# A change to a kernel

A Trainium2 kernel in raw Bass. Each change is traced through the code before it is run; then its result is given, and at the end why.

## The inputs

The reference program's inputs, by name, type and shape:

~~~text
x: float32 [6250, 256]
src: int32 [200000]
dst: int32 [200000]
L0_gnn_W_P_w: float32 [256, 128]
L0_gnn_W_P_b: float32 [128]
L0_gnn_W_pos: float32 [1, 128]
L0_gnn_q1: float32 [128, 128]
L0_gnn_k1: float32 [128, 128]
L0_gnn_v1: float32 [128, 128]
L0_gnn_ln1_s: float32 [128]
L0_gnn_ln1_b: float32 [128]
L0_gnn_q2: float32 [128, 128]
L0_gnn_k2: float32 [128, 128]
L0_gnn_v2: float32 [128, 128]
L0_gnn_ln2_s: float32 [128]
L0_gnn_ln2_b: float32 [128]
L0_gnn_inv_w: float32 [128, 256]
L0_gnn_inv_b: float32 [256]
L0_mix_w_norm1: float32 [256]
L0_mix_w_qkv: float32 [256, 768]
L0_mix_w_out: float32 [256, 256]
L0_mix_b_out: float32 [256]
L0_mix_w_norm2: float32 [256]
L0_ffn_W_gat: float32 [256, 16]
L0_ffn_att_src: float32 [4, 4]
L0_ffn_att_dst: float32 [4, 4]
L0_ffn_b_gat: float32 [16]
L0_ffn_ln_gamma: float32 [16]
L0_ffn_ln_beta: float32 [16]
L0_ffn_W1: float32 [4, 256, 512]
L0_ffn_b1: float32 [4, 512]
L0_ffn_W2: float32 [4, 512, 256]
L0_ffn_b2: float32 [4, 256]
L0_ffn_edge_index: int32 [2, 131072]
~~~

## The kernel

This version passes the check below. Parts that the changes do not touch are left out, as marked.

~~~python
import math
from contextlib import ExitStack, contextmanager
import numpy as np
import concourse.bass as bass
from concourse import mybir
ALU = mybir.AluOpType
ACT = mybir.ActivationFunctionType
AX = mybir.AxisListType.X
AXY = mybir.AxisListType.XY
F32 = mybir.dt.float32
BF16 = mybir.dt.bfloat16
F16 = mybir.dt.float16
I32 = mybir.dt.int32
LANES = 128
PAIR = 2
NODE_TILE = 125
WIDTH = 20
BLOCK = 2 * WIDTH
BUCKETS = 50
RUN = 16
SPANS = 3
SLOTS_F = SPANS * RUN
OWN = 8192
# ... lines 24 to 27 left out
class Chain:
    def __init__(self, eng, sem):
        self.eng, self.sem, self.n = eng, sem, 0
# ... lines 31 to 41 left out
class Graph:
    def __init__(self, nc, name, key, other, edges, parts, nodes):
        self.name, self.key, self.other = name, key, other
        self.parts, self.full = parts, edges // parts
        self.rest = edges - parts * self.full
        self.cols = self.full + (self.rest > 0)
        self.tiles, self.nodes = nodes // NODE_TILE, nodes
        assert self.tiles == BUCKETS
        self.blocks = -(-self.cols // BLOCK)
        self.groups = 2 * self.blocks
        self.width = self.blocks * BLOCK
        self.room = RUN - 1 + PAIR * LANES - 1
        bound = (edges + self.tiles * self.room) // (PAIR * LANES)
        self.pairs = bound + bound % 2
        self.edge_tiles = PAIR * self.pairs
        self.chunks = -(-(self.edge_tiles + SLOTS_F) // LANES)
        self.table = nc.dram_tensor(f"{name}_table", [LANES * LANES * self.chunks], F32, kind="Internal").ap()
        self.loc_rows = nc.dram_tensor(f"{name}_loc_rows", [LANES * LANES * self.chunks], BF16, kind="Internal").ap()
        self.pair_tile = nc.dram_tensor(f"{name}_pair_tile", [self.pairs], I32, kind="Internal").ap()
        self.bases = nc.dram_tensor(f"{name}_bases", [self.groups, 2, BUCKETS * WIDTH], F16, kind="Internal").ap()
# ... lines 62 to 70 left out
NODES = 6250
BLANK_STEP = 15
def constants(nc, ctx):
    def sb(name, shape, dt=F32):
        return ctx.enter_context(nc.sbuf_tensor(name, shape, dt))
# ... lines 76 to 116 left out
def sort_constants(nc, st, kept, pairs, graphs):
    def sb(name, shape, dt=F32):
        return kept.enter_context(nc.sbuf_tensor(f"sort_{name}", shape, dt, side="right"))
# ... lines 120 to 122 left out
    s.low_no = sb("low_no", [LANES, LANES, BLOCK], F16)
# ... lines 124 to 130 left out
    s.prev, s.same, s.before = (sb(n, [LANES, GROUPS]) for n in ("prev", "same", "before"))
# ... lines 132 to 173 left out
def sort_edges(nc, c, s, g):
    p, n, blocks = g.parts, g.groups, g.blocks
    rows = SPANS * LANES
    with ExitStack() as st:
        def sb(name, shape, dt=F32):
            return st.enter_context(nc.sbuf_tensor(f"{g.name}_{name}", shape, dt))
# ... lines 180 to 204 left out
        place_i, low_i, span_i, slot_i = (sb(x, [p, 2, BLOCK], I32) for x in ("place_i", "low_i", "span_i", "slot_i"))
        low, slot = sb("low", [p, 2, BLOCK], F16), sb("slot", [p, 2, BLOCK], F16)
        hot_low = sb("hot_low", [p, 2, LANES, BLOCK], F16)
        hot_slot = sb("hot_slot", [p, SLOTS_F, BLOCK], F16)
        moves = sb("moves", [p, 2, 2, SLOTS_F, BLOCK], F16)
        records = sb("records", [LANES, 2, SLOTS_F])
# ... lines 211 to 213 left out
        base_in = st.enter_context(semaphores(nc, [f"{g.name}_base_in{h}" for h in range(2)]))
# ... lines 215 to 218 left out
        def _(sp):
# ... lines 220 to 225 left out
            sp.dma_start(g.table.rearrange("(p q l) -> p q l", p=LANES, l=LANES),
                         s.zeros[:].unsqueeze(1).broadcast_to([LANES, g.chunks, LANES])).then_inc(m["cleared"], 16)
# ... lines 228 to 237 left out
            for k in range(blocks):
                wait(sp, m["ranked"], 2 * (k - 1))
                sp.dma_start(hot[p:p + 2, k % 2].rearrange("d g b w -> d g (b w)"),
                             g.bases[2 * k:2 * k + 2].rearrange("g d n -> d g n"))\
                    .then_inc(base_in[k % 2], 16)
# ... lines 243 to 245 left out
        def one_hot(dve, k, done):
            wait(dve, m["counted"] if done == k else m["ranked"], k - 1 if done == k else 2 * (k - 1))
            dve.tensor_tensor(hot[0:p, k % 2], s.bucket_no[0:p].unsqueeze(1).broadcast_to([p, 2, BUCKETS, WIDTH]),
                              bucket[:, 2 * k:2 * k + 2].unsqueeze(2).broadcast_to([p, 2, BUCKETS, WIDTH]),
                              ALU.is_equal).then_inc(m["one_hots"], 1)
        @block.vector
        def _(dve):
# ... lines 253 to 344 left out
            for i in range(blocks + 3):
                j, q = i % 2, (i - 1) % 2
                if i < blocks:
                    for h in range(2):
                        dve.wait_ge(m["ranked"], 2 * i + h + 1)
                        ranks = ps_rank[h][0:p].rearrange("p (a x) -> p a x", a=2)[:, :, 0:HALF * WIDTH]
                        dve.tensor_reduce(place_i[:, j, h * WIDTH:(h + 1) * WIDTH],
                                          ranks.rearrange("p a (b w) -> p w a b", w=WIDTH), AXY, ALU.max)\
                            .then_inc(m["reduced"], 1)
                    dve.wait_ge(m["reduced"], 2 * i + 2)
                    wait(dve, m["low16"], i - 1)
                    dve.tensor_scalar(low_i[:, j], place_i[:, j], 4, LANES - 1, ALU.arith_shift_right, ALU.bitwise_and)\
                        .then_inc(m["low"], 1)
# ... lines 358 to 360 left out
                    dve.scalar_tensor_tensor(out=slot_i[:, j], in0=place_i[:, j], scalar=RUN - 1, in1=span_i[:, j],
                                             op0=ALU.bitwise_and, op1=ALU.bitwise_or).then_inc(m["slot"], 1)
                if 0 <= i - 1 < blocks:
                    wait(dve, m["permuted"], i - 2)
# ... lines 365 to 371 left out
                if 0 <= i - 3 < blocks:
                    k = i - 3
                    dve.wait_ge(m["permuted"], k + 1)
                    wait(dve, moved, 16 * SPANS * (k - 1))
                    dve.tensor_reduce(records[:, k % 2], ps_perm[k % 2][:, 0:2 * SLOTS_F]
                                      .rearrange("r (d f) -> r f d", d=2), AX, ALU.add).then_inc(m["records"], 1)
# ... lines 378 to 384 left out
        def _(act):
            for k in range(blocks):
                act.wait_ge(m["low"], k + 1)
                wait(act, m["hot"], k - 1)
                act.copy(low[:, k % 2], low_i[:, k % 2]).then_inc(m["low16"], 1)
                act.wait_ge(m["slot"], k + 1)
                act.copy(slot[:, k % 2], slot_i[:, k % 2]).then_inc(m["slot16"], 1)
        @block.tensor
        def _(pe):
# ... lines 394 to 423 left out
            def permute(k):
                pe.wait_ge(m["hot"], k + 1)
                wait(pe, m["records"], k - 1)
# ... lines 427 to 429 left out
                ins.then_inc(m["permuted"], 1)
            for k in range(blocks):
                pe.wait_ge(m["one_hots"], blocks + k + 1)
                pe.wait_ge(base_in[k % 2], 16 * (k // 2 + 1))
                for h in range(2):
                    wait(pe, m["reduced"], 2 * (k - 1) + h + 1)
# ... lines 436 to 439 left out
                    ins.then_inc(m["ranked"], 1)
# ... lines 441 to 445 left out
        def _(pool):
# ... lines 447 to 449 left out
            for k in range(blocks):
                pool.wait_ge(m["records"], k + 1)
                wait(pool, moved, 16 * SPANS * k)
                for a in range(SPANS):
                    at_row = k * SPANS + a
                    pool.indirect_dma_start(flat, bass.IndirectOffsetOnAxis(ap=dest_sb[:, at_row:at_row + 1], axis=0),
                                            records[:, k % 2, a * RUN:(a + 1) * RUN], None).then_inc(moved, 16)
# ... lines 457 to 465 left out
def unpack(nc, st, c, g, also=None, loc_type=BF16, sign=1.0):
# ... lines 467 to 522 left out
def wait(eng, sem, value):
    if not isinstance(value, int) or value > 0:
        eng.wait_ge(sem, value)
def pipeline(eng, total, slots, parts):
    lags = [lag for lag, _ in parts]
    def step(round_, offset):
        for lag, part in parts:
            n = offset + lag
            if isinstance(round_, int) and not 0 <= round_ * slots + n < total:
                continue
            part(round_ * slots + n, round_ + n // slots, n % slots)
# ... lines 534 to 542 left out
def edge_steps(eng, total, parts, beside=None, last=0):
    lags = [lag for lag, _ in parts]
    for n in range(-max(lags), max(total - min(lags), last)):
# ... lines 546 to 549 left out
        if beside is not None:
            beside(n)
# ... lines 552 to 558 left out
class TileNumbers:
    def __init__(self, nc, eng, tile_of, g):
        self.nc, self.eng, self.tile_of, self.g = nc, eng, tile_of, g
        self.held = {}
        self.load(0)
    def load(self, first):
# ... lines 565 to 567 left out
        _, values = self.nc.values_load_multi_w_load_instructions(
            self.tile_of[0:1, first:first + count], engines=[self.eng.engine], min_val=0, max_val=self.g.tiles - 1,
            skip_runtime_bounds_check_because="the sort writes numbers of node tiles")
# ... lines 571 to 574 left out
def load_local(sp, g, local, sems, used, beside=None, last=0):
# ... lines 576 to 580 left out
    edge_steps(sp, g.edge_tiles // GROUP, [(0, part)], beside, last)
# ... lines 582 to 593 left out
D = HEADS * HEAD
SUMS = D + HEADS
def attend(nc, c, name, g, qs, kv, acc, beside):
    with ExitStack() as st:
        def sb(n, shape, dt=F32):
            return st.enter_context(nc.sbuf_tensor(f"{name}_{n}", shape, dt))
# ... lines 600 to 609 left out
        tile_of = sb("tile_of", [1, g.pairs], I32)
        ps_q, ps_sum = psum("ps_q"), psum("ps_sum")
        ps_dve = st.enter_context(nc.psum_tensor(f"{name}_ps_dve", [LANES, 512], F32))
        weights = ps_dve[:, LANES:LANES + GROUP * HEADS].rearrange("p (e h) -> p e h", e=GROUP)
        m = sem_set(nc, st, name, ["tiles_in", "gaps", "one_hots", "near_hots", "q_ready", "prods",
                                   "dots", "clips", "exps", "exps_out", "weighted", "summed", "added"])
        m["gathered"] = c.gathered[name]
        m["local_in"] = st.enter_context(semaphores(nc, [f"{name}_local_in{j}" for j in range(SLOTS)]))
        total = g.edge_tiles // GROUP
        side = beside(st)
        block = st.enter_context(nc.Block())
        per = GROUP // PAIR
        @block.sync
        def _(sp):
            sp.dma_start(tile_of[:], g.pair_tile.rearrange("(a n) -> a n", a=1)).then_inc(m["tiles_in"], 16)
            side.sync(sp)
            load_local(sp, g, local, m, m["near_hots"], lambda n: side.load(sp, n), side.last)
            side.finish(sp)
        @block.gpsimd
        def _(pool):
            gather_rows(pool, g, lambda j, e: kv_e[:, j, e, :], kv, m["gathered"], used=m["weighted"])
        @block.tensor
        def _(pe):
            pe.wait_ge(m["tiles_in"], 16)
            numbers = TileNumbers(nc, pe, tile_of, g)
            def fetch_q(k, r, j):
                pe.wait_ge(m["near_hots"], k + 1)
                wait(pe, m["prods"], k - 1)
                for p in range(per):
                    t = numbers.of(k * per + p)
                    for e in range(PAIR * p, PAIR * (p + 1)):
                        ins = pe.matmul(ps_q[j % 2][:, e * D:(e + 1) * D], hot_t[:, j % 2, e * LANES:(e + 1) * LANES],
                                        at(qs, t), start=True, stop=True)
# ... lines 643 to 655 left out
            edge_steps(pe, total, [(-2, add_up), (1, fetch_q)], lambda n: side.tensor(pe, n), side.last)
        @block.scalar
        def _(act):
# ... lines 659 to 673 left out
            edge_steps(act, total, [(1, one_hot), (0, exps), (2, gaps)], lambda n: side.scalar(act, n), side.last)
        @block.vector
        def _(dve):
# ... lines 677 to 685 left out
            def near_hot(k, r, j):
                dve.wait_ge(m["local_in"][j], (r + 1) * 16)
                wait(dve, m["q_ready"], k - 1)
                dve.tensor_scalar(hot_t[:, j % 2, :], local[0:NODE_TILE, j], c.lane_no[0:NODE_TILE, :], None, ALU.is_equal)\
# ... lines 690 to 717 left out
GIN = 256
KC = GIN // LANES
# ... lines 720 to 729 left out
class Keys:
    def __init__(self, nc, c, ins, st, tiles, x_turned, ratio, key_values, key_sums, wkv, zeros, ps_kv, ps_sum):
        def sb(n, shape):
            return st.enter_context(nc.sbuf_tensor(f"keys_{n}", shape, F32))
        self.c, self.ins, self.tiles, self.x_turned, self.ratio = c, ins, tiles, x_turned, ratio
        self.key_values, self.key_sums = key_values, key_sums
        self.wkv, self.w1 = wkv.rearrange("p (c n) -> p c n", c=KC), sb("w1", [LANES, KC])
        self.xT = sb("xT", [LANES, 2, KC, NODE_TILE])
        self.k_raw, self.k_exp, self.k = (sb(n, [NODE_TILE, GIN]) for n in ("k_raw", "k_exp", "k"))
        self.v = sb("v", [NODE_TILE, 2, KC, LANES + 1])
        self.ps_kv, self.zeros, self.ps_sums = ps_kv, zeros, ps_sum[:, 0:KC * (LANES + 1)]
        self.ps_sum = [ps_sum[:, ch * (LANES + 1):(ch + 1) * (LANES + 1)] for ch in range(KC)]
        self.m = sem_set(nc, st, "keys", ["w_in", "w_ready", "kv_ps", "k_copied", "v_copied", "k_min", "k_exped",
                                          "k_ready", "summed", "values"])
        self.x_in = st.enter_context(semaphores(nc, [f"keys_x_in{h}" for h in range(2)]))
        self.last = KEYS_PACE * (tiles - 1) + 11
# ... lines 746 to 749 left out
        m, ins = self.m, self.ins
# ... lines 751 to 809 left out
    def scalar(self, act, n):
        m = self.m
        t = self.tile_at(n, 4)
        if t is not None:
            act.wait_ge(m["kv_ps"], t + 1)
            wait(act, m["k_ready"], t)
            act.activation(self.k_raw[:], self.ps_kv[0:NODE_TILE, 0:GIN], ACT.Identity, scale=at2(self.ratio, t))\
                .then_inc(m["k_copied"], 1)
            wait(act, m["summed"], t - 1)
            act.activation(self.v[:, t % 2, :, 0:LANES],
                           self.ps_kv[0:NODE_TILE, GIN:2 * GIN].rearrange("p (c n) -> p c n", c=KC), ACT.Identity,
                           scale=at2(self.ratio, t)).then_inc(m["v_copied"], 1)
# ... lines 822 to 826 left out
class Placed:
    def __init__(self, nc, c, st, g):
        self.g, self.blocks, self.first, self.moved = g, g.blocks, SCATTER_FIRST, c.moved[g.name]
        self.dest = st.enter_context(nc.sbuf_tensor("placed_dest", [LANES, g.blocks * SPANS], I32))
        self.late = st.enter_context(nc.sbuf_tensor("placed_late", [LANES, g.blocks - SCATTER_FIRST, SLOTS_F], F32))
        self.early = None
    def records(self, k):
        return self.early[:, k] if k < self.first else self.late[:, k - self.first]
    def scatter(self, pool, begin, end):
        flat = self.g.table.rearrange("(n e) -> n e", e=1)
        for k in range(begin, end):
            wait(pool, self.moved, 16 * SPANS * k)
            for a in range(SPANS):
                at_row = k * SPANS + a
                pool.indirect_dma_start(flat, bass.IndirectOffsetOnAxis(ap=self.dest[:, at_row:at_row + 1], axis=0),
                                        self.records(k)[:, a * RUN:(a + 1) * RUN], None).then_inc(self.moved, 16)
    def scattered(self, pool, end):
        pool.wait_ge(self.moved, 16 * SPANS * end)
class Steps:
    def __init__(self, eng, sem):
        self.eng, self.sem, self.n = eng, sem, 0
    def __call__(self, ins):
        ins.then_inc(self.sem, 1)
        self.n = self.n + 1
    def wait(self):
        wait(self.eng, self.sem, self.n)
PREP, COUNT, COUNT_GAP, MID, LOOP, LOOP_PACE, ROUNDS = 6, 15, 30, 75, 158, 9, 4
PART = BLOCK // ROUNDS
PASTS, DESTS = 5, 14
class LateSort:
    def __init__(self, nc, c, st, s, g, arena, placed, banks):
        self.nc, self.c, self.s, self.g, self.placed = nc, c, s, g, placed
        self.ps_rank, self.ps = banks[0:2], banks[2]
        p, n, blocks = g.parts, g.groups, g.blocks
        here = 0
        def sb(lanes, shape, dt, at=None):
            nonlocal here
            size = 2 if dt == F16 else 4
            count = math.prod(shape)
            begin = here if at is None else at
            words = -(-count * size // 4)
            if at is None:
                here = here + words
            assert begin + words <= arena.shape[1]
            flat = arena[0:lanes, begin:begin + words]
            flat = (flat if dt == F32 else flat.bitcast(dt))[:, 0:count]
            if len(shape) == 2:
                return flat.rearrange("p (a b) -> p a b", b=shape[1])
            if len(shape) == 3:
                return flat.rearrange("p (a b c) -> p a b c", b=shape[1], c=shape[2])
            return flat
        self.bucket = sb(p, [2 * blocks, WIDTH], F16)
        self.digits = sb(p, [2, blocks, BLOCK], F16)
        self.hot = sb(LANES, [2, BUCKETS, WIDTH], F16)
        self.base16 = sb(n, [2, BUCKETS * WIDTH], F16)
# ... lines 882 to 888 stand in the diff
        shared = here
        placed.early = sb(LANES, [placed.first, SLOTS_F], F32)
        self.hot_low = sb(p, [LANES, BLOCK], F16)
        self.hot_slot = sb(p, [SLOTS_F, BLOCK], F16)
        self.moves = sb(p, [2, SLOTS_F * BLOCK], F16).rearrange("p d (f w) -> p d f w", w=BLOCK)
        here = shared
        self.key, self.other, self.bucket_i, self.record, self.part_i = (sb(p, [g.cols], I32) for _ in range(5))
# ... lines 896 to 898 left out
        self.base_i, self.base_d = (sb(n, [BUCKETS, WIDTH], I32) for _ in range(2))
        self.group_sum, self.shift, self.rows_f, self.tiles_f = (sb(n, [BUCKETS], F32) for _ in range(4))
        self.rows_i, self.tiles_i = (sb(n, [BUCKETS], I32) for _ in range(2))
        self.row0, self.tile0, self.dest = (sb(n, [small], F32) for _ in range(3))
        self.dest_i, self.dest_d = (sb(n, [small], I32) for _ in range(2))
        self.dest_f, self.dest_step = (sb(n, [2, small], F32) for _ in range(2))
        self.past = sb(small, [blocks, SPANS * LANES], F16, at=shared)
# ... lines 906 to 912 stand in the diff
        return k if late == 0 and 0 <= k < self.g.blocks else None
    def count_at(self, n, offset):
        h, i = divmod(n - COUNT - offset, COUNT_GAP)
        return (h, i) if 0 <= h < 2 and i < self.g.blocks else None
    def sync(self, sp):
        m, g = self.m, self.g
        for to, edges in ((self.key, g.key), (self.other, g.other)):
            deal(sp, to[:, 0:g.full], edges[0:g.parts * g.full].rearrange("(p n) -> p n", p=g.parts), m["lists_in"])
        sp.dma_start(g.table.rearrange("(p q l) -> p q l", p=LANES, l=LANES),
                     self.s.zeros[:].unsqueeze(1).broadcast_to([LANES, g.chunks, LANES])).then_inc(m["cleared"], 16)
        words = BLANK_STEP * g.source.shape[1]
        pieces = 2 * BLANK_STEP
        sp.dma_start(g.source[NODES:NODES + BLANK_STEP * LANES].rearrange("(p k) d -> p (k d)", p=LANES)
                     .rearrange("p (q l) -> p q l", q=pieces),
                     self.s.zeros[:, 0:words // pieces].unsqueeze(1).broadcast_to([LANES, pieces, words // pieces]))\
            .then_inc(m["cleared"], 16)
    def load(self, sp, n):
# ... lines 930 to 943 left out
        if k is not None:
            if k == 0:
                sp.wait_ge(m["bases_out"], 16)
            wait(sp, m["ranked"], ROUNDS * k)
            sp.dma_start(self.hot[g.parts:g.parts + 2].rearrange("d g b w -> d g (b w)"),
                         g.bases[2 * k:2 * k + 2].rearrange("g d n -> d g n")).then_inc(m["base_in"], 16)
# ... lines 950 to 952 left out
    def prepare(self, dve, n):
        m, g, step = self.m, self.g, self.steps
# ... lines 955 to 973 left out
        if n == PREP + 3:
            step.wait()
            step(dve.tensor_scalar(self.part_i, self.other, float(g.nodes - 1), float(OWN), ALU.min, ALU.add))
# ... lines 977 to 995 left out
        m, p, step = self.m, self.g.parts, self.steps
# ... lines 997 to 1013 left out
    def middle(self, dve, n):
        m, g, step = self.m, self.g, self.steps
# ... lines 1016 to 1113 left out
        if n == MID + 41:
            dve.wait_ge(m["dests"], 1)
            dests = self.ps[:, 0:at_half].rearrange("r (k a d) -> r d k a", a=SPANS, d=2)
            step(dve.tensor_tensor(self.low_dest, dests[:, 1],
                                   self.s.row_start[:].unsqueeze(1).broadcast_to([LANES, g.blocks, SPANS]), ALU.add))
            step.wait()
            dve.scalar_tensor_tensor(out=self.placed.dest[:].rearrange("r (k a) -> r k a", a=SPANS), in0=dests[:, 0],
# ... lines 1121 to 1128 left out
    def one_hot(self, dve, k, h):
        p = self.g.parts
        dve.tensor_tensor(self.hot[0:p, h], self.s.low_no[0:p, 0:BUCKETS, 0:WIDTH],
                          self.bucket[:, 2 * k + h].unsqueeze(1).broadcast_to([p, BUCKETS, WIDTH]), ALU.is_equal)\
            .then_inc(self.m["hots"], 1)
    def loop(self, dve, n):
        m, g, step = self.m, self.g, self.steps
        p = g.parts
        k = self.block_at(n, -1)
        if k is not None:
            if k == 0:
                dve.wait_ge(m["counted"], 2 * g.blocks)
            wait(dve, m["ranked"], ROUNDS * k - 2)
            self.one_hot(dve, k, 0)
        k = self.block_at(n, 2)
        if k is not None:
            wait(dve, m["ranked"], ROUNDS * k)
            self.one_hot(dve, k, 1)
        for r in range(ROUNDS):
            k = self.block_at(n, 3 + r)
            if k is not None:
                dve.wait_ge(m["ranked"], ROUNDS * k + r + 1)
                wait(dve, m["slot"], k)
                dve.tensor_reduce(self.place_i[:, r * PART:(r + 1) * PART],
                                  self.ps_rank[r % 2][0:p, 0:BUCKETS * PART].rearrange("p (b w) -> p w b", w=PART),
                                  AX, ALU.max).then_inc(m["reduced"], 1)
        k = self.block_at(n, 7)
        if k is not None:
            dve.wait_ge(m["reduced"], ROUNDS * (k + 1))
            wait(dve, m["spread"], 4 * k)
            dve.tensor_scalar(self.low_i, self.place_i, 4, LANES - 1, ALU.arith_shift_right, ALU.bitwise_and)\
                .then_inc(m["low"], 1)
            step(dve.tensor_scalar(self.span_i, self.place_i, 11, 4, ALU.arith_shift_right, ALU.logical_shift_left))
            step.wait()
            dve.scalar_tensor_tensor(out=self.slot_i, in0=self.place_i, scalar=RUN - 1, in1=self.span_i,
                                     op0=ALU.bitwise_and, op1=ALU.bitwise_or).then_inc(m["slot"], 1)
        for half in range(2):
            k = self.block_at(n, 9 + half)
            if k is not None:
                dve.wait_ge(m["low"], k + 1)
                wait(dve, m["permuted"], k)
                rows = slice(half * LANES // 2, (half + 1) * LANES // 2)
                dve.tensor_tensor(self.hot_low[:, rows], self.s.low_no[0:p, rows],
                                  self.low_i.unsqueeze(1).broadcast_to([p, LANES // 2, BLOCK]), ALU.is_equal)\
                    .then_inc(m["spread"], 1)
# ... lines 1174 to 1185 stand in the diff
        k = self.block_at(n, 18)
        if k is not None:
            dve.wait_ge(m["permuted"], k + 1)
            dve.tensor_reduce(self.placed.records(k), self.ps[:, 0:2 * SLOTS_F].rearrange("r (d f) -> r f d", d=2), AX,
                              ALU.add).then_inc(m["records"], 1)
    def vector(self, dve, n):
# ... lines 1192 to 1198 left out
        if n == self.last - 1:
            dve.wait_ge(self.m["records"], self.g.blocks)
            dve.wait_ge(self.m["dest_ready"], 1)
    def tensor(self, pe, n):
# ... lines 1203 to 1240 left out
            pe.matmul(self.ps[0:1, 0:half], s.ones16[0:BUCKETS, :], self.past_tile[:, half:], start=True, stop=True)\
                .then_inc(m["owners"], 1)
        for r in range(ROUNDS):
            k = self.block_at(n, 2 + r)
            if k is not None:
                h, w = divmod(r * PART, WIDTH)
                if k + r == 0:
# ... lines 1248 to 1253 stand in the diff
                    .then_inc(m["ranked"], 1)
        for q in range(4):
            k = self.block_at(n, 14 + q)
            if k is not None:
                if q == 0:
                    pe.wait_ge(m["spread"], 4 * (k + 1))
                    wait(pe, m["records"], k)
                    if k == 0:
                        pe.wait_ge(m["tile_ready"], 2)
                for w in range(q * BLOCK // 4, (q + 1) * BLOCK // 4):
                    ins = pe.matmul(self.ps[:, 0:2 * SLOTS_F], self.hot_low[:, :, w], self.moves[:, :, :, w],
                                    start=w == 0, stop=w == BLOCK - 1)
                if q == 3:
                    ins.then_inc(m["permuted"], 1)
class KeysAndSort:
    def __init__(self, nc, c, ins, st, tiles, x_turned, ratio, key_values, key_sums, marks, g, arena, placed):
        banks = [st.enter_context(nc.psum_tensor(f"late_ps{i}", [LANES, 512], F32)) for i in range(3)]
        free = arena.shape[1] - 2 * KC * GIN
        self.keys = Keys(nc, c, ins, st, tiles, x_turned, ratio, key_values, key_sums, arena[:, free:], marks.zeros,
                         banks[0], banks[1])
        self.sort = LateSort(nc, c, st, marks, g, arena[:, 0:free], placed, banks)
        self.sort.banks_free = self.keys.m["values"]
        self.last = self.sort.last
    def sync(self, sp):
        self.sort.sync(sp)
        self.keys.sync(sp)
    def load(self, sp, n):
        self.keys.load(sp, n)
        self.sort.load(sp, n)
    def finish(self, sp):
        self.sort.finish(sp)
    def vector(self, dve, n):
        self.keys.vector(dve, n)
        self.sort.vector(dve, n)
    def tensor(self, pe, n):
        self.keys.tensor(pe, n)
        self.sort.tensor(pe, n)
    def scalar(self, act, n):
        self.keys.scalar(act, n)
class Mix:
    def __init__(self, nc, c, ins, st, X, x_in, mean, rstd, mean_rstd, mix_rstd, key_values, key_sums):
        def sb(n, shape, dt=F32):
            return st.enter_context(nc.sbuf_tensor(f"mix_{n}", shape, dt))
        def psum(n):
            return st.enter_context(nc.psum_tensor(f"mix_{n}", [LANES, 512], F32))
        self.c, self.ins, self.X, self.tiles, self.two = c, ins, X, X.shape[1], KC * NODE_TILE
        self.mean, self.rstd, self.mean_rstd, self.mix_rstd = mean, rstd, mean_rstd, mix_rstd
        self.key_values, self.key_sums, self.x_in = key_values, key_sums, x_in
        self.wq, self.wo = sb("wq", [LANES, KC, GIN]), sb("wo", [LANES, KC, GIN])
        self.w1 = sb("w1", [LANES, KC])
        self.b, self.w2 = sb("b", [1, GIN]), sb("w2", [NODE_TILE, GIN])
        self.xr = sb("xr", [NODE_TILE, GIN])
        self.xT = sb("xT", [LANES, KC, NODE_TILE])
        self.q_raw, self.q, self.den, self.o = (sb(n, [LANES, self.two]) for n in ("q_raw", "q", "den", "o"))
        self.H = sb("H", [NODE_TILE, MIX_RING, GIN])
        self.square, self.scaled = self.xr, sb("scaled", [NODE_TILE, GIN])
        self.shift = sb("shift", [NODE_TILE, GIN])
        self.ms = sb("ms", [NODE_TILE, self.tiles])
        turned_q, self.ps_o, self.ps_h = (psum(n) for n in ("ps_t_q", "ps_o", "ps_h"))
        self.ps_t, self.ps_q = turned_q[:, 0:self.two], turned_q[:, self.two:2 * self.two]
        self.m = sem_set(nc, st, "mix", ["w_in", "w_ready", "normed", "turned", "turned_sb", "q_ps", "q_copied",
                                         "q_min", "q_exped", "q_ready", "o_ps", "den", "inverse", "o_ready", "h_ps",
                                         "h_base", "h_out", "squared", "stepped", "shifted", "ms", "root", "roots", "scaled",
                                         "finished"])
        self.last = MIX_PACE * (self.tiles - 1) + 21 + MIX_BATCH
# ... lines 1319 to 1325 left out
        m, ins = self.m, self.ins
# ... lines 1327 to 1505 left out
def enter(nc, c, ins, x_in, X, E, qs, kv, acc, mean, rstd, mean_rstd, mix_rstd, ratio, x_turned):
    tiles = X.shape[1]
    chunks = tiles // CHUNK
    early = CHUNK + 4
    with ExitStack() as st:
        def sb(n, shape, dt=F32):
            return st.enter_context(nc.sbuf_tensor(f"enter_{n}", shape, dt))
# ... lines 1513 to 1558 left out
        def _(pool):
            pool.memset(acc[:], 0.0).then_inc(m["cleared"], 1)
            pool.wait_ge(m["cleared"], 1)
        @block.vector
        def _(dve):
# ... lines 1564 to 1580 left out
            def deviation(t):
# ... lines 1582 to 1585 left out
                dve.tensor_tensor(ratio[:, a], ratio[:, a], var[:, a], ALU.mult).then_inc(m["ms_ready"], 1)
            def scales(t):
# ... lines 1588 to 1592 left out
                dve.tensor_tensor(mix_rstd[:, a], ratio[:, a], rstd[:, a], ALU.mult).then_inc(m["scales"], 1)
# ... lines 1594 to 1653 left out
        def _(act):
# ... lines 1655 to 1669 left out
            def copy_kv(t, h):
                act.wait_ge(m["qkv"], t + 1)
                act.copy(qs[:, t], ps_p[0:NODE_TILE, 0:D]).then_inc(m["q_copied"], 1)
# ... lines 1673 to 1691 left out
class Norm:
    def __init__(self, nc, c, name, st, acc, E, scale, shift):
        def sb(n, shape):
            return st.enter_context(nc.sbuf_tensor(f"{name}_{n}", shape, F32))
        self.c, self.acc, self.E, self.scale, self.shift = c, acc, E, scale, shift
        self.s, self.b = sb("s", [NODE_TILE, D]), sb("b", [NODE_TILE, D])
        self.mean, self.var = sb("mean", [NODE_TILE, E.shape[1]]), sb("var", [NODE_TILE, E.shape[1]])
        self.tmp = sb("tmp", [NODE_TILE, CHUNK, D])
        self.m = sem_set(nc, st, name, ["w_in", "var_ready", "root_ready", "normed"])
# ... lines 1701 to 1730 left out
def between(nc, c, ins, acc, E, qs, kv, placed):
    tiles = E.shape[1]
    chunks = tiles // CHUNK
    with ExitStack() as st:
        def sb(n, shape, dt=F32):
            return st.enter_context(nc.sbuf_tensor(f"between_{n}", shape, dt))
# ... lines 1737 to 1760 left out
        def _(pool):
            for i in range(chunks):
                pool.wait_ge(normal.m["normed"], i + 1)
                pool.memset(acc[:, i * CHUNK:(i + 1) * CHUNK], 0.0).then_inc(m["cleared"], 1)
# ... lines 1765 to 1791 left out
        def _(act):
# ... lines 1793 to 1796 left out
            def copy_qkv(t, h):
                act.wait_ge(m["qkv"], t + 1)
                act.copy(qs[:, t], ps_p[h][0:NODE_TILE, 0:D]).then_inc(m["q_copied"], 1)
# ... lines 1800 to 1811 left out
def leave(nc, c, ins, acc, E, X, mean, rstd, row, a_dst, best, table, x_rows, x_turned, layer, rows_stored, placed):
    tiles = E.shape[1]
    chunks = tiles // CHUNK
    with ExitStack() as st:
        def sb(n, shape, dt=F32):
            return st.enter_context(nc.sbuf_tensor(f"leave_{n}", shape, dt))
# ... lines 1818 to 1862 left out
        def _(pe):
# ... lines 1864 to 1874 left out
            def turn_x(t, h):
# ... lines 1876 to 1880 left out
                ins.then_inc(m["x_turned"], 1)
# ... lines 1882 to 1900 left out
        def _(act):
# ... lines 1902 to 1905 left out
            def norm(t, h):
                act.wait_ge(m["stats"], t // CHUNK + 1)
                wait(act, m["x_turned"], t - 1)
                act.activation(xn[:, h, :], X[:, t], ACT.Identity, scale=at2(rstd, t), bias=at2(mean_rstd, t))\
                    .then_inc(m["normed"], 1)
            def copy_x_turned(t, h):
                act.wait_ge(m["x_turned"], t + 1)
# ... lines 1913 to 1973 left out
def neighbour_max(nc, c, g, table, best, src_sb, layer, rows_stored):
    with ExitStack() as st:
        def sb(n, shape, dt=F32):
            return st.enter_context(nc.sbuf_tensor(f"max_{n}", shape, dt))
# ... lines 1978 to 1992 left out
        spread = [m["spread0"], m["spread1"], m["spread2"], m["spread3"]]
# ... lines 1994 to 2011 left out
        def _(pe):
# ... lines 2013 to 2019 left out
            def spread_a(k, r, j):
                pe.wait_ge(m["a_sb"], k + 1)
                for n in range(4):
                    wait(pe, topped[n], k)
                    pe.matmul(ps_b[n][0:NODE_TILE, :], c.pick_head[:, n, :], a_t[:, j % 2, :], start=True, stop=True)\
                        .then_inc(spread[n], 1)
# ... lines 2026 to 2038 left out
        def _(dve):
# ... lines 2040 to 2047 left out
            def tops(k, r, j):
                dve.wait_ge(m["far_ready"], k + 1)
                wait(dve, m["maxed"], 2 * (k - 2) + 2)
                for n in range(4):
                    dve.wait_ge(spread[n], k + 1)
# ... lines 2053 to 2068 left out
    tiles = row.shape[1]
    with ExitStack() as st:
        def sb(n, shape):
            return st.enter_context(nc.sbuf_tensor(f"self_{n}", shape, F32))
# ... lines 2073 to 2100 left out
def neighbour_sum(nc, c, g, src_sb, node_info, gacc, ans):
    pairs = WIDE // PAIR
    with ExitStack() as st:
        def sb(n, shape, dt=F32):
            return st.enter_context(nc.sbuf_tensor(f"gs_{n}", shape, dt))
# ... lines 2106 to 2141 left out
        def _(pool):
            def weigh(k, r, j):
                pool.wait_ge(m["exps"], k + 1)
                pool.tensor_tensor(vals[:, k % 4, :, 0:FE].rearrange("p e (h x) -> p e h x", h=FH),
                                  src_of(k)[:, :, 0:FE].rearrange("p e (h x) -> p e h x", h=FH),
                                  vals[:, k % 4, :, FE:FE + FH].unsqueeze(3)
                                  .broadcast_to([LANES, WIDE, FH, EXPERTS]), ALU.mult).then_inc(m["weighted"], 1)
# ... lines 2149 to 2152 left out
            def low(k, r, j):
# ... lines 2154 to 2209 left out
        def _(dve):
# ... lines 2211 to 2219 left out
            def one_hot(k, r, j):
                wait(dve, m["summed"], (k - 4) + 1)
                dve.tensor_tensor(hot[:, k % 4], node_no[:], g.loc[:, bass.ds(k * WIDE, WIDE)].unsqueeze(2)
                                  .broadcast_to([LANES, WIDE, NODE_TILE]), ALU.is_equal).then_inc(m["one_hots"], 1)
# ... lines 2224 to 2250 left out
    tiles = gacc.shape[1]
    with ExitStack() as st:
        def sb(n, shape):
            return st.enter_context(nc.sbuf_tensor(f"gate_{n}", shape, F32))
# ... lines 2255 to 2325 left out
class Experts:
    def __init__(self, nc, c, ins, tiles, x_turned, outs, st):
        def sb(n, shape):
            return st.enter_context(nc.sbuf_tensor(f"ex_{n}", shape, F32, side="right"))
        self.nc, self.c, self.ins, self.x_turned, self.outs = nc, c, ins, x_turned, outs
        self.steps = tiles // 2
        self.units = self.steps * PARTS
        self.w1 = sb("w1", [LANES, EXPERTS, KC, HIDDEN])
        self.w2 = sb("w2", [LANES, EXPERTS, HC, GIN])
        self.b1 = sb("b1", [LANES, EXPERTS, HC])
        self.b2 = sb("b2", [NODE_TILE, EXPERTS, GIN])
        self.m = sem_set(nc, st, "ex", ["w_in", "hidden", "gelus", "summed", "added"])
        self.loads = 16 * (2 + 2 * EXPERTS)
        self.last = FIRST + (self.units + 16) * 4 // 3 + 2
    def load_weights(self, sp):
        m, ins = self.m, self.ins
# ... lines 2342 to 2348 left out
        def sb(n, shape):
            return st.enter_context(self.nc.sbuf_tensor(f"ex_{n}", shape, F32))
# ... lines 2351 to 2360 left out
    def load_x(self, sp, s):
        wait(sp, self.m["hidden"], PARTS * (s - 1))
        sp.dma_start(self.xT[:, s % 2].rearrange("p t c n -> p t (c n)"),
                     self.x_turned[2 * s:2 * s + 2].rearrange("t p f -> p t f")).then_inc(self.x_in[s % 2], 16)
# ... lines 2365 to 2434 left out
class Answer:
    def __init__(self, nc, st, x_rows, outs, tiles):
        self.nc, self.x_rows, self.outs, self.pairs = nc, x_rows, outs, tiles // 2
        self.early = st.enter_context(nc.sbuf_tensor("ans_early", [NODE_TILE, EARLY, 2, ALL], F32, side="right"))
        self.loaded = st.enter_context(semaphores(nc, [f"ans_loaded{j}" for j in range(HELD)]))
    def more(self, st):
        self.late = st.enter_context(self.nc.sbuf_tensor("ans_late", [NODE_TILE, HELD - EARLY, 2, ALL], F32))
    def slot(self, p):
# ... lines 2443 to 2448 left out
def answer(nc, ans, gate, out):
    with ExitStack() as st:
# ... lines 2451 to 2473 left out
        def _(dve):
            for p in range(pairs):
                dve.wait_ge(ans.loaded[p % HELD], 64 * (p // HELD + 1))
                for e in range(EXPERTS):
                    for n in range(2):
                        x = ans.slot(p)[:, n, EXPERTS * GIN:ALL]
                        if e:
                            dve.wait_ge(m["added"], PARTS * p + 2 * e + n - 1)
                        dve.scalar_tensor_tensor(out=x, in0=ans.slot(p)[:, n, e * GIN:(e + 1) * GIN],
                                                 scalar=at(gate, 2 * p + n)[:, e:e + 1], in1=x, op0=ALU.mult,
                                                 op1=ALU.add).then_inc(m["added"], 1)
def program(nc, ins, out):
    with ExitStack() as ctx:
        moved = {n: ctx.enter_context(nc.semaphore(f"{n}_moved")) for n in ("gnn", "gat")}
        gathered = {n: [ctx.enter_context(nc.semaphore(f"{n}_gathered{j}")) for j in range(SLOTS)]
                    for n in ("att1", "att2", "max")}
        c = constants(nc, ctx)
        c.moved, c.gathered = moved, gathered
        gnn = Graph(nc, "gnn", ins["src"], ins["dst"], 200000, NODE_TILE, 6250)
        ei = ins["L0_ffn_edge_index"]
        gat = Graph(nc, "gat", ei[1], ei[0], 131072, NODE_TILE, 6250)
        tiles = gnn.tiles
        kv = nc.dram_tensor("kv", [NODES + BLANK_STEP * LANES, 2 * D], F32, kind="Internal").ap()
        x_rows = nc.dram_tensor("x_rows", [gnn.nodes, GIN], F32, kind="Internal").ap()
        x_turned = nc.dram_tensor("x_turned", [tiles, LANES, KC * NODE_TILE], F32, kind="Internal").ap()
        outs = nc.dram_tensor("outs", [tiles, NODE_TILE, EXPERTS * GIN], F32, kind="Internal").ap()
        rows = nc.dram_tensor("rows", [NODES + BLANK_STEP * LANES, ROW], F32, kind="Internal").ap()
        gnn.source, gat.source = kv, rows
        rows_stored, = ctx.enter_context(semaphores(nc, ["rows_stored"]))
        kept = ExitStack()
        marks = place(nc, c, gnn, kept, max(gnn.pairs, gat.pairs))
        def sb(stack, name, shape, dt=F32):
            return stack.enter_context(nc.sbuf_tensor(name, shape, dt))
# ... lines 2507 to 2509 left out
        arena = sb(x_stack, "X", [LANES, tiles * GIN])
        X = arena[0:NODE_TILE, :].rearrange("p (t d) -> p t d", d=GIN)
        with ExitStack() as gs:
            placed = Placed(nc, c, gs, gat)
            E = sb(gs, "E", [NODE_TILE, tiles, D])
            x_in = gs.enter_context(semaphores(nc, [f"x_in{i}" for i in range(tiles // CHUNK)]))
            x_again = gs.enter_context(semaphores(nc, [f"x_again{i}" for i in range(tiles // CHUNK)]))
            unpack(nc, gs, c, gnn, lambda sp: load_x(sp, ins, X, x_in), F32, -1.0)
            acc = sb(gs, "acc", [NODE_TILE, tiles, SUMS])
            mean_rstd, mix_rstd, ratio = (sb(gs, n, [NODE_TILE, tiles]) for n in ("mean_rstd", "mix_rstd", "ratio"))
            key_values = sb(gs, "key_values", [LANES, KC, LANES])
            key_sums = sb(gs, "key_sums", [LANES, KC, LANES])
            mix = dict(ins=ins, X=X, x_in=x_again, mean=mean, rstd=rstd, mean_rstd=mean_rstd, mix_rstd=mix_rstd,
                       key_values=key_values, key_sums=key_sums)
            with ExitStack() as qs_stack:
                qs = sb(qs_stack, "qs", [NODE_TILE, tiles, D])
                enter(nc, c, ins, x_in, X, E, qs, kv, acc, mean, rstd, mean_rstd, mix_rstd, ratio, x_turned)
                attend(nc, c, "att1", gnn, qs, kv, acc,
                       lambda st: KeysAndSort(nc, c, ins, st, tiles, x_turned, ratio, key_values, key_sums, marks, gat,
                                              arena, placed))
                kept.close()
                between(nc, c, ins, acc, E, qs, kv, placed)
                attend(nc, c, "att2", gnn, qs, kv, acc, lambda st: Mix(nc, c, st=st, **mix))
            row, a_dst, best = (routed.enter_context(nc.sbuf_tensor(n, [NODE_TILE, tiles, width], F32, side="right"))
                                for n, width in (("row", ROW), ("a_dst", FH), ("best", FH)))
            layer = Experts(nc, c, ins, tiles, x_turned, outs, weights)
            leave(nc, c, ins, acc, E, X, mean, rstd, row, a_dst, best, rows, x_rows, x_turned, layer, rows_stored,
                  placed)
        x_stack.close()
        gate = sb(ctx, "gate", [NODE_TILE, tiles, EXPERTS])
        with ExitStack() as gs:
            gacc = sb(gs, "gacc", [NODE_TILE, tiles, FE + FH])
            node_info = sb(gs, "node_info", [NODE_TILE, tiles, SPLIT, 2 * FH], BF16)
            with ExitStack() as edges:
                src_sb = sb(edges, "src_sb", [LANES, gat.edge_tiles, FE + FH])
                unpack(nc, edges, c, gat)
                neighbour_max(nc, c, gat, rows, best, src_sb, layer, rows_stored)
# ... lines 2547 to 2549 left out
                neighbour_sum(nc, c, gat, src_sb, node_info, gacc, ans)
# ... lines 2551 to 2558 left out
    arrays, ins = {}, {}
# ... lines 2560 to 2562 left out
        ins[name] = nc.dram_tensor(f"in_{name}", a.shape, mybir.dt.from_np(a.dtype), kind="ExternalInput").ap()
# ... lines 2564 to 2567 left out
~~~

## The check

Each version is built for the chip and then run in the instruction-level simulator with its race detector on. The run must end, and the outputs must be finite and agree with the reference within bounds. A version can fail by a data race, a semaphore race, a deadlock, NaN or inf, wrong values, a read of memory that it has not written, or a refusal by the build. The simulator fills memory that was never written with NaN and refuses most reads of bytes that still belong to an earlier tile.

## Change 1, to the kernel above

~~~diff
--- before.py
+++ after.py
@@ -882,7 +882,8 @@
         self.past_tile = sb(BUCKETS, [g.pairs], F16)
         self.tiles_sb = sb(1, [g.pairs], I32)
         self.low_dest = sb(LANES, [blocks, SPANS], F32)
-        self.place_i, self.low_i, self.span_i, self.slot_i = (sb(p, [BLOCK], I32) for _ in range(4))
+        self.place_i, self.span_i = (sb(p, [BLOCK], I32) for _ in range(2))
+        self.low_i, self.slot_i = (banks[1][0:p, i * BLOCK:(i + 1) * BLOCK].bitcast(I32) for i in range(2))
         small = BUCKETS + 1
         self.row0_t, self.tile0_t = sb(small, [n], F32), sb(BUCKETS, [1], F32)
         self.step_t = sb(small, [2, blocks], F16)
@@ -906,7 +907,7 @@
         self.m = sem_set(nc, st, "late", ["lists_in", "edges_in", "rest_clear", "steps", "half_hots", "counted", "copied",
                                           "sums_in", "sums", "digits_out", "bases_out", "turn_in", "turned", "dests_in",
                                           "dests", "dest_ready", "owners", "tile_ready", "tiles_out", "cleared",
-                                          "base_in", "hots", "ranked", "reduced", "low", "slot", "spread", "permuted", "records"])
+                                          "base_in", "hots", "ranked", "reduced", "low", "slot", "slots", "spread", "permuted", "records"])
         self.last = LOOP + LOOP_PACE * (blocks - 1) + 20
     def block_at(self, n, offset):
         k, late = divmod(n - LOOP - offset, LOOP_PACE)
@@ -1174,12 +1175,13 @@
         k = self.block_at(n, 11)
         if k is not None:
             dve.wait_ge(m["slot"], k + 1)
-            step(dve.tensor_tensor(self.hot_slot, self.s.low_no[0:p, OWN // LANES:OWN // LANES + SLOTS_F],
-                                   self.slot_i.unsqueeze(1).broadcast_to([p, SLOTS_F, BLOCK]), ALU.is_equal))
+            dve.tensor_tensor(self.hot_slot, self.s.low_no[0:p, OWN // LANES:OWN // LANES + SLOTS_F],
+                              self.slot_i.unsqueeze(1).broadcast_to([p, SLOTS_F, BLOCK]), ALU.is_equal)\
+                .then_inc(m["slots"], 1)
         for d in range(2):
             k = self.block_at(n, 12 + d)
             if k is not None:
-                step.wait()
+                dve.wait_ge(m["slots"], k + 1)
                 dve.tensor_tensor(self.moves[:, d], self.hot_slot,
                                   self.digits[:, d, k].unsqueeze(1).broadcast_to([p, SLOTS_F, BLOCK]), ALU.mult)\
                     .then_inc(m["spread"], 1)
@@ -1248,6 +1250,8 @@
                     pe.wait_ge(self.banks_free, KC)
                 pe.wait_ge(m["hots"], 2 * k + h + 1)
                 pe.wait_ge(m["base_in"], 16 * (k + 1))
+                if r == 1:
+                    wait(pe, m["slots"], k)
                 wait(pe, m["reduced"], ROUNDS * k + r - 1)
                 pe.matmul(self.ps_rank[r % 2][0:p, 0:BUCKETS * PART].rearrange("p (b w) -> p b w", w=PART),
                           s.rank[0:p + 2, 0:p], self.hot[0:p + 2, h, :, w:w + PART], start=True, stop=True)\
~~~

### Trace

1. The diff, hunk by hunk.
 - Hunk 1: `low_i` and `slot_i` leave the SBUF arena and become int32 views of `banks[1][0:p]`, columns 0–39 and 40–79. `place_i` and `span_i` stay, and later arena offsets shrink.
 - Hunk 2: adds semaphore `slots`.
 - Hunk 3: `hot_slot` increments `slots` instead of the `steps` counter, and the two `moves` writes wait `slots >= k + 1` instead of `step.wait()`.
 - Hunk 4: the rank matmul of round r == 1 waits `slots >= k`.

2. Owner of the bank. `self.ps_rank, self.ps = banks[0:2], banks[2]`, so `banks[1]` is `ps_rank[1]`. Rounds r = 1 and r = 3 write it at `0:BUCKETS * PART` = 0:500 (PART = 40 // 4 = 10). The new views, columns 0–79, lie inside that output. `gat` has parts 125, so p = 125 and all four quadrants are shared. Everything depends on lifetimes. `Keys` also receives `banks[1]` as `ps_sum`.

3. Operand legality.
 - `low_i`: `tensor_scalar` reads SBUF int32 `place_i` and writes int32 to PSUM. The Trainium skill's PSUM page allows VectorE writes of 4-byte dtypes there. Starts are bytes 0 and 160, both multiples of 4.
 - `slot_i`: both inputs of `scalar_tensor_tensor` (`place_i`, `span_i`) are SBUF.
 - `hot_low` and `hot_slot` read `low_no` from SBUF plus one PSUM operand, within the limit of one PSUM tensor input.
 - The view is [125, 40], the shape that `sb(p, [BLOCK], I32)` returned, so the unsqueeze and broadcast are unchanged. `bitcast` keeps the 4-byte width. Only VectorE reads these names in the printed code.

4. Does block 0 write `low_i` while a matmul or a reduction still uses the bank? For k = 0 the PE runs r = 0, 1, 2, 3 at offsets 2–5 and DVE reduces at offsets 3–6. At offset 7 comes `dve.wait_ge(m["reduced"], ROUNDS * (k + 1))`, value 4. The fourth reduction waited `ranked >= 4`, so the r = 3 matmul is complete and its data has been consumed. The `low_i` write follows; `slot_i` follows after `step.wait()`. Keys' use of the bank precedes the first rank matmul through `pe.wait_ge(self.banks_free, KC)`, and DVE's write follows that matmul.

5. Can block 1 overwrite these values early? PE r = 0 of k = 1 goes to bank 0 and needs `reduced >= 3`, so it may overlap DVE work without touching bank 1. r = 1 needs `reduced >= 4`, which alone would permit a write during `low_i`'s life; the added `wait(pe, m["slots"], 1)` withholds it until `hot_slot` of block 0 completes. For k = 0 the value is 0 and no wait is emitted, correctly, since nothing has been stored. r = 3 comes later on the same PE queue and needs `reduced >= 6`. A middle block, k = 5: r = 1 needs `reduced >= 20` and `slots >= 5`, which means blocks 0–4. The last block has no successor round, so its values remain until read.

6. Does `slots` also cover the readers of `low_i`? `hot_low` is issued in two halves at offsets 9 and 10, and `hot_slot` at 11. The increment sits on `hot_slot` alone. The question is whether both halves have finished reading when it fires. The PSUM page describes VectorE's queue as strict FIFO, and the VectorE page has the pipeline emptied between held operations. `hot_slot` comes after the halves on that engine. Its completion therefore comes after their reads; the remaining doubt is only whether the detector credits that order.

7. Bank conflicts at disjoint columns. Between `reduced = 4(k+1)` and `slots = k+1` the printed PE traffic is r = 0 of block k+1 on bank 0, permutation matmuls on `banks[2]`, and attention matmuls on other PSUM tensors. ScalarE in `KeysAndSort.scalar` serves only Keys, whose PSUM read `ps_kv` is bank 0. Nothing else printed enters bank 1 in that window.

8. Could the new wait close a cycle? r = 1 of block k is issued at n = LOOP + 9k + 3; `hot_slot` of block k-1 at LOOP + 9(k-1) + 11 = LOOP + 9k + 2. DVE is therefore needed one step back. Round r = 2 at 9k + 4 already needs `reduced >= 4k + 1`, produced by DVE at 9k + 3, the same lag. Before 9k + 2 DVE waits for `permuted >= k - 1` on the hot halves of block k-1, produced by the PE at offset 17 of block k-2, n = LOOP + 9k - 1. At 9k + 2 itself, `one_hot(k, 1)` needs `ranked >= 4k`, finished with the preceding block. No demand runs to a PE instruction behind the new wait.

9. Waits removed with `step.wait()`. It covered `hot_slot` and older steps. `hot_slot` is now covered by `slots >= k + 1` for both `moves`; `span_i` was already awaited before `slot_i`. Later `step.wait()` calls compare against a count that no longer includes `hot_slot`, consistently, because the increment went too. Reuse of `hot_slot`, `low_i` and `slot_i` by block k+1 follows `wait(dve, m["spread"], 4 * k)` at offset 7: for k = 1, `spread >= 4` includes both halves and both `moves`. `slots` has one incrementer, in order, so counts 1, 2, … are unambiguous.

10. Values in PSUM. Rank matmuls use `start=True`, so the next round overwrites the int32 patterns rather than adding to them. The reduction of r = 1 waits for `ranked` and reads only fresh columns 0–499. VectorE writes leave the written-bits alone. Arena offsets after the removed views fall by 80 words, with `shared`, `early` and `past` moving together, so the overlays keep their relation.

11. Weighing. The riskiest new access is the r = 1 rank matmul over columns 0–79 while the one-hots still read them; `wait(pe, m["slots"], k)` closes it, and `reduced >= 4(k+1)` closes the opposite direction. No deadlock, illegal operand or stale value follows from the printed lines. The forecast is a pass, with slight doubt left for left-out users of bank 1.

Verdict before the run: it passes the check (chance of passing: 88 in 100).

### Result

The version passed the check. It also gave the right result on a Trainium2 chip.

## Why change 1 passed

A near version failed with a data race:

~~~text
PsumBankConflict: PSUM bank conflict (core 0): DVE WRITE(att1_ps_dve) and the earlier Activation WRITE(att1_ps_dve) both use PSUM bank 4, partitions 0-31, and nothing orders them: the earlier instruction is Activation instruction #1564 and engine DVE is only synchronized with Activation instructions through #1557.
Prior Instruction I-30580 : ACT Activation wait:S[att1_clips]>=166 out=[dt.float32@att1_ps_dve_set+128:[[512, 128], [1, 32]]] in=[dt.float32@att1_clipped_set+32:[[64, 128], [1, 32]], 0, 1, 0] func=ActivationFunctionType.Exp  update:S[att1_exps]++1
[cut]
~~~

From that version to this one (the hunks that bear on the fault; 5 others are left out):

~~~diff
--- before.py
+++ after.py
@@ -884,5 +884,5 @@
         self.low_dest = sb(LANES, [blocks, SPANS], F32)
         self.place_i, self.span_i = (sb(p, [BLOCK], I32) for _ in range(2))
-        self.low_i, self.slot_i = (ps_dve[0:p, i * BLOCK:(i + 1) * BLOCK].bitcast(I32) for i in range(2))
+        self.low_i, self.slot_i = (banks[1][0:p, i * BLOCK:(i + 1) * BLOCK].bitcast(I32) for i in range(2))
         small = BUCKETS + 1
         self.row0_t, self.tile0_t = sb(small, [n], F32), sb(BUCKETS, [1], F32)
@@ -1176,10 +1176,11 @@
         if k is not None:
             dve.wait_ge(m["slot"], k + 1)
-            step(dve.tensor_tensor(self.hot_slot, self.s.low_no[0:p, OWN // LANES:OWN // LANES + SLOTS_F],
-                                   self.slot_i.unsqueeze(1).broadcast_to([p, SLOTS_F, BLOCK]), ALU.is_equal))
+            dve.tensor_tensor(self.hot_slot, self.s.low_no[0:p, OWN // LANES:OWN // LANES + SLOTS_F],
+                              self.slot_i.unsqueeze(1).broadcast_to([p, SLOTS_F, BLOCK]), ALU.is_equal)\
+                .then_inc(m["slots"], 1)
         for d in range(2):
             k = self.block_at(n, 12 + d)
             if k is not None:
-                step.wait()
+                dve.wait_ge(m["slots"], k + 1)
                 dve.tensor_tensor(self.moves[:, d], self.hot_slot,
                                   self.digits[:, d, k].unsqueeze(1).broadcast_to([p, SLOTS_F, BLOCK]), ALU.mult)\
@@ -1250,4 +1251,6 @@
                 pe.wait_ge(m["hots"], 2 * k + h + 1)
                 pe.wait_ge(m["base_in"], 16 * (k + 1))
+                if r == 1:
+                    wait(pe, m["slots"], k)
                 wait(pe, m["reduced"], ROUNDS * k + r - 1)
                 pe.matmul(self.ps_rank[r % 2][0:p, 0:BUCKETS * PART].rearrange("p (b w) -> p b w", w=PART),
~~~

The risky act is placing `low_i` and `slot_i` in a PSUM bank that another engine writes. The message reports two engines using one bank and quadrant with nothing to order them; the PSUM page says that such accesses collide even at disjoint columns.

The near version put the views in `ps_dve`, columns 0–79. ScalarE's exponentials write that bank at +128, 32 columns. The message reports a DVE write against Activation instruction #1564, with DVE synchronized only through #1557; the DVE instruction is cut, so it is likely the `low_i` or `slot_i` write. Nothing in the sort's printed waits concerns the exponentials.

The version that passes uses `banks[1][0:p, i * BLOCK:(i + 1) * BLOCK]`. In the printed loop only rank rounds 1 and 3, on the PE, and DVE use it, and both directions are ordered. `dve.wait_ge(m["reduced"], ROUNDS * (k + 1))` puts the writes after the block's fourth reduction, which itself waited for that block's fourth matmul. `if r == 1: wait(pe, m["slots"], k)` holds the next block's first write to the bank until `hot_slot`, the last reader, has completed. Round 0 goes to bank 0 and needs no such wait.

The near run shows the cost of the wrong bank; omitting the `slots` wait with the views in `banks[1]` is not run.

The trace in hindsight. The forecast was right. Steps 4, 5 and 6 decided it: `reduced` reaching 4(k+1) before the writes, `slots` reaching k before round 1 of block k, and `hot_slot` as the last reader.



Step 6 cites held operations without showing that `hot_slot` is held; its strict-FIFO argument carries it. The pass settles its doubt about whether the detector credits that order. Steps 4 and 7 rest partly on left-out lines: which Keys accesses precede `values`, and any other user of `banks[1]`. The pass shows that no such user conflicted.

To carry over. When scratch values move into a PSUM bank, list every engine that touches that bank in the same quadrants, at any columns, and find a wait before the scratch write and another before the next foreign access.
